# First version of a hand-synchronised five-engine pipeline for linear cross-attention followed by a 4-bit dequantised feed-forward over 16 batches

A Trainium2 kernel in raw Bass, reviewed for correctness before it was run.

## The reference

~~~python
import numpy as np
import jax
import jax.numpy as jnp
def _softmax(x, axis=-1):
    return jax.nn.softmax(x, axis=axis)
def _gelu(x):
    return jax.nn.gelu(x, approximate=True)
def _silu(x):
    return jax.nn.silu(x)
def _sigmoid(x):
    return jax.nn.sigmoid(x)
def _layernorm(x, axis=-1, eps=1e-05):
    m = jnp.mean(x, axis=axis, keepdims=True)
    v = jnp.var(x, axis=axis, keepdims=True)
    return (x - m) / jnp.sqrt(v + eps)
def _scatter_add(tgt, idx, src, axis=0):
    return tgt.at[idx].add(src)
def _segment_sum(src, seg, n):
    return jax.ops.segment_sum(src, seg, n)
kernel_name = 'mk_xattn_ffn_d1_seqx_r4_c453dc'
def setup_inputs(seed: int=0):
    np.random.seed(seed)
    _w = jnp.asarray
    def _rec_inputs():
        import jax
        import jax.numpy as jnp
        _rk = jax.random.key(seed)
        x = -0.0003929 + 0.9999 * jax.random.normal(jax.random.fold_in(_rk, 1), (16, 128, 1024), jnp.float32)
        _lenS = 128 - jax.random.randint(jax.random.fold_in(_rk, 7), (16,), 0, max(1, 128 // 4) + 1, jnp.int32)
        _lenS2 = 128 - jax.random.randint(jax.random.fold_in(_rk, 8), (16,), 0, max(1, 128 // 4) + 1, jnp.int32)
        _ctx_4096P = jax.random.normal(jax.random.fold_in(_rk, 11), (16, 16, 1024), jnp.float32)
        _ctx_4096c = jax.random.dirichlet(jax.random.fold_in(_rk, 511), 0.3 * jnp.ones((16,), jnp.float32), (16, 128))
        _ctx_4096t = jnp.einsum('bsk,bkd->bsd', _ctx_4096c, _ctx_4096P)
        _ctx_4096t = _ctx_4096t * jax.lax.rsqrt(jnp.mean(jnp.square(_ctx_4096t)) + 1e-12) * 0.953939
        ctx_4096 = 2.81802e-05 + 1.00001 * (_ctx_4096t + 0.3 * jax.random.normal(jax.random.fold_in(_rk, 611), (16, 128, 1024), jnp.float32))
        return (x, ctx_4096)
    x, ctx_4096 = _rec_inputs()
    def _L0_xattn_setup():
        import jax, jax.numpy as jnp
        import numpy as np
        DIM = 128
        HEADS = 8
        DIM_HEAD = 64
        HIDDEN = HEADS * DIM_HEAD
        SCALE = DIM_HEAD ** (-0.5)
        key = jax.random.key(seed)
        ks = jax.random.split(key, 9)
        b, n = (8, 1024)
        std = 1.0 / np.sqrt(DIM)
        return {'q': jax.random.normal(ks[0], (b, DIM, n), jnp.float32), 'k': jax.random.normal(ks[1], (b, DIM, n), jnp.float32), 'v': jax.random.normal(ks[2], (b, DIM, n), jnp.float32), 'Wq': jax.random.normal(ks[3], (HIDDEN, DIM), jnp.float32) * std, 'Wk': jax.random.normal(ks[4], (HIDDEN, DIM), jnp.float32) * std, 'Wv': jax.random.normal(ks[5], (HIDDEN, DIM), jnp.float32) * std, 'Wo': jax.random.normal(ks[6], (DIM, HIDDEN), jnp.float32) * (1.0 / np.sqrt(HIDDEN)), 'bo': jax.random.normal(ks[7], (DIM,), jnp.float32) * 0.01, 'g': jnp.ones((1, DIM, 1), jnp.float32)}
    _L0_xattn_all = _L0_xattn_setup()
    _L0_xattn_in = {k: v for k, v in _L0_xattn_all.items() if k in ('Wq', 'Wk', 'Wv', 'Wo', 'bo', 'g')}
    del _L0_xattn_all
    def _L0_ffn_setup():
        import jax, jax.numpy as jnp
        import numpy as np
        B, S, IN, OUT = (4, 512, 1024, 1024)
        def _dequant_weight(qweight, scales, zeros):
            low = qweight & 15
            high = qweight >> 4 & 15
            w_int = jnp.stack([low, high], axis=1).reshape(-1, qweight.shape[1])
            zp = jnp.round(zeros / scales)
            return (w_int.astype(jnp.float32) - zp.T) * scales.T
        key = jax.random.key(seed)
        k_x, k_q, k_s, k_z, k_b = jax.random.split(key, 5)
        x = jax.random.normal(k_x, (B, S, IN), dtype=jnp.float32)
        qweight = jax.random.randint(k_q, (IN // 2, OUT), 0, 64, dtype=jnp.int32)
        scales = jax.random.uniform(k_s, (OUT, 1), minval=0.01, maxval=0.05, dtype=jnp.float32)
        zeros = jax.random.normal(k_z, (OUT, 1), dtype=jnp.float32) * 0.1
        bias = jax.random.normal(k_b, (OUT,), dtype=jnp.float32) * 0.02
        return {'x': x, 'qweight': qweight, 'scales': scales, 'zeros': zeros, 'bias': bias}
    _L0_ffn_all = _L0_ffn_setup()
    _L0_ffn_in = {k: v for k, v in _L0_ffn_all.items() if k in ('qweight', 'scales', 'zeros', 'bias')}
    del _L0_ffn_all
    return {'x': x, 'ctx_4096': ctx_4096, 'L0_xattn_Wq': _L0_xattn_in['Wq'], 'L0_xattn_Wk': _L0_xattn_in['Wk'], 'L0_xattn_Wv': _L0_xattn_in['Wv'], 'L0_xattn_Wo': _L0_xattn_in['Wo'], 'L0_xattn_bo': _L0_xattn_in['bo'], 'L0_xattn_g': _L0_xattn_in['g'], 'L0_ffn_qweight': _L0_ffn_in['qweight'], 'L0_ffn_scales': _L0_ffn_in['scales'], 'L0_ffn_zeros': _L0_ffn_in['zeros'], 'L0_ffn_bias': _L0_ffn_in['bias']}
def reference(x, ctx_4096, L0_xattn_Wq, L0_xattn_Wk, L0_xattn_Wv, L0_xattn_Wo, L0_xattn_bo, L0_xattn_g, L0_ffn_qweight, L0_ffn_scales, L0_ffn_zeros, L0_ffn_bias):
    import jax
    import jax.numpy as jnp
    def _L0_xattn_ref(q, k, v, Wq, Wk, Wv, Wo, bo, g):
        import jax, jax.numpy as jnp
        import numpy as np
        DIM = 128
        HEADS = 8
        DIM_HEAD = 64
        HIDDEN = HEADS * DIM_HEAD
        SCALE = DIM_HEAD ** (-0.5)
        b = q.shape[0]
        qh = jnp.einsum('bcn,oc->bon', q, Wq).reshape(b, HEADS, DIM_HEAD, -1)
        kh = jnp.einsum('bcn,oc->bon', k, Wk).reshape(b, HEADS, DIM_HEAD, -1)
        vh = jnp.einsum('bcn,oc->bon', v, Wv).reshape(b, HEADS, DIM_HEAD, -1)
        qh = jax.nn.softmax(qh, axis=-2) * SCALE
        kh = jax.nn.softmax(kh, axis=-1)
        context = jnp.einsum('bhdn,bhen->bhde', kh, vh)
        out = jnp.einsum('bhde,bhdn->bhen', context, qh)
        out = out.reshape(b, HIDDEN, -1)
        out = jnp.einsum('bcn,oc->bon', out, Wo) + bo[None, :, None]
        norm = jnp.maximum(jnp.sqrt(jnp.sum(out * out, axis=1, keepdims=True)), 1e-12)
        return out / norm * g * np.sqrt(DIM)
    def _L0_ffn_ref(x, qweight, scales, zeros, bias):
        import jax, jax.numpy as jnp
        import numpy as np
        B, S, IN, OUT = (4, 512, 1024, 1024)
        def _dequant_weight(qweight, scales, zeros):
            low = qweight & 15
            high = qweight >> 4 & 15
            w_int = jnp.stack([low, high], axis=1).reshape(-1, qweight.shape[1])
            zp = jnp.round(zeros / scales)
            return (w_int.astype(jnp.float32) - zp.T) * scales.T
        w = _dequant_weight(qweight, scales, zeros)
        y = jnp.einsum('bsi,io->bso', x.astype(jnp.float32), w) + bias
        return y.astype(x.dtype)
    x = x + _L0_xattn_ref(_layernorm(x, axis=-1), ctx_4096, ctx_4096, L0_xattn_Wq, L0_xattn_Wk, L0_xattn_Wv, L0_xattn_Wo, L0_xattn_bo, L0_xattn_g)
    x = x + _L0_ffn_ref(_layernorm(x, axis=-1), L0_ffn_qweight, L0_ffn_scales, L0_ffn_zeros, L0_ffn_bias)
    return x
_drawn_inputs = setup_inputs
def setup_inputs(seed=0):
    import zlib
    import numpy as np
    out = dict(_drawn_inputs(seed))
    spreads = {'L0_xattn_g': (1.0, 0.2)}
    factors = {'L0_ffn_zeros': 8.0, 'L0_ffn_bias': 8.0}
    for name, (base, spread) in spreads.items():
        noise = np.random.default_rng([zlib.crc32(name.encode()), seed]).standard_normal(out[name].shape)
        drawn = base * np.exp(spread * noise) if base else spread * noise
        out[name] = jnp.asarray(drawn.astype(out[name].dtype))
    for name, factor in factors.items():
        out[name] = (out[name] * factor).astype(out[name].dtype)
    return out
~~~

## The kernel

A first version; none has passed the check yet.

The kernel fuses layernorm, linear attention with softmaxed q and k, output projection with channel normalisation, a second layernorm and an int4 feed-forward. It overlaps the feed-forward of batch i-2, the mixing of batch i-1, the projections of batch i and the normalisation of batch i+1 in one trip. Wv and Wo are folded into one matrix per head, and the zero point is applied as a rank-one correction on row sums. Projections use hi/lo float32r splits and the feed-forward uses float16 splits. Explicit semaphores order every engine, with the loop rolled two batches per trip after peeled first trips.

~~~python
from contextlib import ExitStack
import numpy as np
import concourse.bass as bass
from concourse import mybir
F32 = mybir.dt.float32
F32R = mybir.dt.float32r
F16 = mybir.dt.float16
I32 = mybir.dt.int32
ALU = mybir.AluOpType
ACT = mybir.ActivationFunctionType
AX_X = mybir.AxisListType.X
P = 128
BANK = 512
STEPS = 8
LN_EPS = 1e-5
NORM_FLOOR_SQ = 1e-24
ROUND = 1.5 * 2.0 ** 23
def build(nc, x, ctx_in, wq, wk, wv, wo, bo, g, qweight, scales, zeros, bias, out):
    NB, DIM, N = x.shape
    HID = wq.shape[0]
    DH = 64
    HEADS = HID // DH
    HC = HID // P
    TC = N // P
    HALVES = N // BANK
    OUT = qweight.shape[1]
    RC = qweight.shape[0] // P
    assert DIM == P and TC == STEPS and HC == 4 and OUT == N and 2 * RC == TC
    q_scale = DH ** -0.5
    g_scale = float(np.sqrt(DIM))
    with ExitStack() as ctx:
        def sb(name, shape, dt=F32):
            return ctx.enter_context(nc.sbuf_tensor(name, shape, dt))
        def psum(name, shape):
            return ctx.enter_context(nc.psum_tensor(name, shape, F32))
        def sem(name):
            return ctx.enter_context(nc.semaphore(name))
        ident = sb("ident", [P, P])
        ones = sb("ones", [P, 1])
        neg_half = sb("neg_half", [P, TC])
        eps_col = sb("eps_col", [P, 1])
        minus_col = sb("minus_col", [P, 1])
        wq_hi = sb("wq_hi", [P, HID], F32R)
        wq_lo = sb("wq_lo", [P, HID], F32R)
        wk_hi = sb("wk_hi", [P, HID], F32R)
        wk_lo = sb("wk_lo", [P, HID], F32R)
        vo = sb("vo", [P, HEADS * P])
        w_int = sb("w_int", [P, 2, RC, OUT], F16)
        scale_bc = sb("scale_bc", [P, OUT])
        zero_bc = sb("zero_bc", [P, OUT])
        bias_bc = sb("bias_bc", [P, OUT])
        bo_col = sb("bo_col", [P, 1])
        gs_col = sb("gs_col", [P, 1])
        bogs_col = sb("bogs_col", [P, 1])
        x_in = [sb(f"x_in{s}", [P, N]) for s in range(2)]
        c_in = [sb(f"c_in{s}", [P, N]) for s in range(2)]
        x_res = sb("x_res", [P, N])
        xn = sb("xn", [P, N])
        xn_hi = [sb(f"xn_hi{s}", [P, N], F32R) for s in range(2)]
        xn_lo = [sb(f"xn_lo{s}", [P, N], F32R) for s in range(2)]
        c_hi = sb("c_hi", [P, N], F32R)
        c_lo = sb("c_lo", [P, N], F32R)
        c_t = [sb(f"c_t{s}", [P, TC, P]) for s in range(2)]
        stats1 = sb("stats1", [P, 2, 6])
        mv1 = sb("mv1", [P, 2])
        ve1 = sb("ve1", [P, 1])
        rstd1 = sb("rstd1", [P, 1])
        QR = 4
        q_exp = sb("q_exp", [P, QR, HID])
        q_nmax = sb("q_nmax", [P, QR, HEADS])
        q_sum = sb("q_sum", [P, QR, HEADS])
        q_rec = sb("q_rec", [P, QR, HEADS])
        k_exp = sb("k_exp", [P, 2, N])
        k_nmax = sb("k_nmax", [P, HC])
        k_sum = sb("k_sum", [P, 2, HC])
        k_rec = sb("k_rec", [P, HC])
        k_t = sb("k_t", [P, TC, HID])
        q_t = [sb(f"q_t{s}", [P, HC, N]) for s in range(2)]
        m_t = sb("m_t", [P, HID])
        g_t = sb("g_t", [P, HC, P])
        og = sb("og", [P, N])
        sq = sb("sq", [P, N])
        n2 = sb("n2", [P, TC])
        rn = sb("rn", [P, TC])
        att = sb("att", [P, N])
        x2 = sb("x2", [P, N])
        stats2 = sb("stats2", [P, 2, 6])
        mv2 = sb("mv2", [P, 2])
        ve2 = sb("ve2", [P, 1])
        rstd2 = sb("rstd2", [P, 1])
        mr2 = sb("mr2", [P, 1])
        nmr2 = sb("nmr2", [P, 1])
        rs2 = sb("rs2", [P, 1])
        nrs2 = sb("nrs2", [P, 1])
        x2n = sb("x2n", [P, 2, RC * P])
        x2b = sb("x2b", [P, N])
        x2_hi = sb("x2_hi", [P, TC, P], F16)
        x2_lo = sb("x2_lo", [P, TC, P], F16)
        y = sb("y", [P, OUT])
        q_packed = q_t[0][:].bitcast(I32).rearrange("p c n -> p (c n)").rearrange("p (m o) -> p m o", m=RC)
        q_nibble = q_t[1][:].bitcast(I32).rearrange("p c n -> p (c n)").rearrange("p (m o) -> p m o", m=RC)
        k_flat = k_t[:].rearrange("p t h -> p (t h)")
        wq_in = k_flat[:, 0:HID].rearrange("p (k c) -> p k c", k=HC)
        wk_in = k_flat[:, HID:2 * HID].rearrange("p (k c) -> p k c", k=HC)
        wv_in = k_flat[:, 2 * HID:3 * HID].rearrange("p (k c) -> p k c", k=HC)
        wo_in = k_flat[:, 3 * HID:4 * HID]
        wo_t = k_flat[:, 4 * HID:5 * HID].rearrange("p (k o) -> p k o", k=HC)
        wq_tf = k_flat[:, 5 * HID:6 * HID]
        wk_tf = k_flat[:, 6 * HID:7 * HID]
        ps_q = psum("ps_q", [P, BANK])
        ps_k = psum("ps_k", [P, HALVES * BANK])
        ps_tq = psum("ps_tq", [P, BANK])
        ps_tk = psum("ps_tk", [P, BANK])
        ps_m = psum("ps_m", [P, BANK])
        ps_o = [psum(f"ps_o{h}", [P, BANK]) for h in range(2)]
        w_loaded = sem("w_loaded")
        consts_made = sem("consts_made")
        gs_done = sem("gs_done")
        set_dve = sem("set_dve")
        set_pe = sem("set_pe")
        x_loaded = sem("x_loaded")
        c_loaded = sem("c_loaded")
        xres_loaded = sem("xres_loaded")
        y_stored = sem("y_stored")
        stats1_part = sem("stats1_part")
        stats1_done = sem("stats1_done")
        ve1_done = sem("ve1_done")
        rstd1_done = sem("rstd1_done")
        xn_done = sem("xn_done")
        xnhi_done = sem("xnhi_done")
        xnlo_done = sem("xnlo_done")
        chi_done = sem("chi_done")
        clo_done = sem("clo_done")
        q_ready = sem("q_ready")
        k_ready = sem("k_ready")
        qmax_done = sem("qmax_done")
        qsub_done = sem("qsub_done")
        qexp_done = sem("qexp_done")
        qsum_done = sem("qsum_done")
        qrec_done = sem("qrec_done")
        qs_done = sem("qs_done")
        tq_ready = sem("tq_ready")
        tq_moved = sem("tq_moved")
        kmax_done = sem("kmax_done")
        kexp_done = sem("kexp_done")
        tk_ready = sem("tk_ready")
        tk_moved = sem("tk_moved")
        tc_ready = sem("tc_ready")
        tc_moved = sem("tc_moved")
        m_ready = sem("m_ready")
        m_moved = sem("m_moved")
        krec_done = sem("krec_done")
        g_ready = sem("g_ready")
        g_moved = sem("g_moved")
        out_ready = sem("out_ready")
        og_done = sem("og_done")
        sq_done = sem("sq_done")
        n2_ready = sem("n2_ready")
        n2_moved = sem("n2_moved")
        rn_done = sem("rn_done")
        rb_ready = sem("rb_ready")
        att_done = sem("att_done")
        x2_done = sem("x2_done")
        stats2_part = sem("stats2_part")
        stats2_done = sem("stats2_done")
        rstd2_steps = sem("rstd2_steps")
        x2n_done = sem("x2n_done")
        nrs_done = sem("nrs_done")
        x2b_done = sem("x2b_done")
        x2c_done = sem("x2c_done")
        tx_ready = sem("tx_ready")
        x2hi_done = sem("x2hi_done")
        x2lo_done = sem("x2lo_done")
        y_ready = sem("y_ready")
        ymul_done = sem("ymul_done")
        y_done = sem("y_done")
        def upto(eng, semaphore, value):
            if isinstance(value, int) and value <= 0:
                return
            eng.wait_ge(semaphore, value)
        def alone(eng):
            eng.wait_ge(w_loaded, 16)
        FIRST, LAST = -1, NB + 2
        LOOP = (3, NB - 1)
        def pipeline(eng, iteration, end=LOOP[1]):
            def peeled(i):
                iteration(i, i % 2, i + 1 < NB, 0 <= i < NB, 0 <= i - 1 < NB, 0 <= i - 2 < NB)
            for i in range(FIRST, LOOP[0]):
                peeled(i)
            with eng.Fori(LOOP[0], end, 2) as i:
                iteration(i, LOOP[0] % 2, True, True, True, True)
                iteration(i + 1, (LOOP[0] + 1) % 2, True, True, True, True)
            for i in range(end, LAST):
                peeled(i)
        def halves(ap):
            return [ap[:, h * BANK:(h + 1) * BANK] for h in range(HALVES)]
        block = ctx.enter_context(nc.Block())
        @block.sync
        def _(sp):
            for dst, src in (
                (wq_in, wq.rearrange("(k p) c -> p k c", p=P)),
                (wk_in, wk.rearrange("(k p) c -> p k c", p=P)),
                (wv_in, wv.rearrange("(k p) c -> p k c", p=P)),
                (wo_in, wo),
                (bo_col[:], bo.rearrange("(p a) -> p a", a=1)),
                (gs_col[:], g.rearrange("a p b -> (a p) b")),
                (scale_bc[:], scales.rearrange("n a -> a n").to_broadcast([P, OUT])),
                (zero_bc[:], zeros.rearrange("n a -> a n").to_broadcast([P, OUT])),
                (bias_bc[:], bias.rearrange("(a n) -> a n", a=1).to_broadcast([P, OUT])),
                (q_packed, qweight.rearrange("(m p) o -> p m o", p=P)),
            ):
                sp.dma_start(dst, src).then_inc(w_loaded, 16)
            def load(b, s):
                sp.dma_start(x_in[s][:], x[b]).then_inc(x_loaded, 16)
                sp.dma_start(c_in[s][:], ctx_in[b]).then_inc(c_loaded, 16)
            load(0, 0)
            load(1, 1)
            def iteration(i, s, do_n, do_a, do_c, do_f):
                f = i - 2
                if do_c:
                    c = i - 1
                    alone(sp)
                    upto(sp, x2_done, c)
                    sp.dma_start(x_res[:], x[c]).then_inc(xres_loaded, 16)
                if not isinstance(i, int) or 0 <= i < NB - 2:
                    alone(sp)
                    upto(sp, xn_done, i + 1)
                    sp.dma_start(x_in[s][:], x[i + 2]).then_inc(x_loaded, 16)
                    alone(sp)
                    upto(sp, chi_done, i + 1)
                    upto(sp, clo_done, i + 1)
                    alone(sp)
                    upto(sp, tc_ready, 2 * (i + 1))
                    sp.dma_start(c_in[s][:], ctx_in[i + 2]).then_inc(c_loaded, 16)
                if do_f:
                    alone(sp)
                    upto(sp, y_done, 2 * (f + 1))
                    sp.dma_start(out[f], y[:]).then_inc(y_stored, 16)
            pipeline(sp, iteration, end=NB - 3)
            sp.wait_ge(y_stored, 16 * NB)
        @block.gpsimd
        def _(pool):
            nc.gpsimd.memset(ident[:], 0.0).then_inc(consts_made, 1)
            nc.gpsimd.memset(ones[:], 1.0).then_inc(consts_made, 1)
            nc.gpsimd.memset(neg_half[:], -0.5).then_inc(consts_made, 1)
            nc.gpsimd.memset(eps_col[:], LN_EPS).then_inc(consts_made, 1)
            nc.gpsimd.memset(minus_col[:], -1.0).then_inc(consts_made, 1)
            pool.wait_ge(consts_made, 5)
            nc.gpsimd.affine_select(out=ident[:], in_=ident[:], compare_op=ALU.not_equal, fill=1.0,
                                    base=0, pattern=[[-1, P]], channel_multiplier=1).then_inc(consts_made, 1)
            def iteration(i, s, do_n, do_a, do_c, do_f):
                n, a, c, f = i + 1, i, i - 1, i - 2
                def scale_q(j):
                    r = j % QR
                    upto(pool, qrec_done, 8 * a + j + 1)
                    chunk = q_exp[:, r, :].rearrange("p (h d) -> p h d", h=HEADS)
                    rec = q_rec[:, r, :].unsqueeze(2).to_broadcast([P, HEADS, DH])
                    nc.gpsimd.tensor_tensor(chunk, chunk, rec, ALU.mult).then_inc(qs_done, 1)
                for j in range(STEPS):
                    if j == 0 and do_f:
                        upto(pool, n2_moved, f + 1)
                        nc.gpsimd.tensor_tensor(rn[:], n2[:], neg_half[:], ALU.pow).then_inc(rn_done, 1)
                    if j >= 1 and do_a:
                        scale_q(j - 1)
                    if j == 1 and do_f:
                        upto(pool, att_done, 2 * (f + 1))
                        upto(pool, xres_loaded, 16 * (f + 1))
                        upto(pool, x2c_done, f)
                        nc.gpsimd.tensor_tensor(x2[:], att[:], x_res[:], ALU.add).then_inc(x2_done, 1)
                    if j == 2 and do_f:
                        upto(pool, stats2_done, f + 1)
                        nc.gpsimd.tensor_tensor(ve2[:], mv2[:, 1:2], eps_col[:], ALU.add).then_inc(rstd2_steps, 1)
                        upto(pool, rstd2_steps, 4 * f + 1)
                        nc.gpsimd.tensor_tensor(rstd2[:], ve2[:], neg_half[:, 0:1], ALU.pow).then_inc(rstd2_steps, 1)
                        upto(pool, rstd2_steps, 4 * f + 2)
                        nc.gpsimd.tensor_tensor(mr2[:], mv2[:, 0:1], rstd2[:], ALU.mult).then_inc(rstd2_steps, 1)
                        upto(pool, rstd2_steps, 4 * f + 3)
                        nc.gpsimd.tensor_tensor(nmr2[:], mr2[:], minus_col[:], ALU.mult).then_inc(rstd2_steps, 1)
                    if j == 3 and do_f:
                        upto(pool, y_done, 2 * f)
                        upto(pool, x2_done, f + 1)
                        nc.gpsimd.tensor_tensor(x2b[:], x2[:], bias_bc[:], ALU.add).then_inc(x2b_done, 1)
                    if j == 4 and do_n:
                        upto(pool, stats1_done, n + 1)
                        nc.gpsimd.tensor_tensor(ve1[:], mv1[:, 1:2], eps_col[:], ALU.add).then_inc(ve1_done, 1)
                        upto(pool, ve1_done, n + 1)
                        nc.gpsimd.tensor_tensor(rstd1[:], ve1[:], neg_half[:, 0:1], ALU.pow).then_inc(rstd1_done, 1)
                    if j == 5 and do_n:
                        upto(pool, chi_done, n + 1)
                        nc.gpsimd.tensor_tensor(c_lo[:], c_in[1 - s][:], c_hi[:].bitcast(F32),
                                                ALU.subtract).then_inc(clo_done, 1)
                    if j == 7 and do_n:
                        upto(pool, xnhi_done, n + 1)
                        upto(pool, q_ready, 8 * (n - 1))
                        nc.gpsimd.tensor_tensor(xn_lo[1 - s][:], xn[:], xn_hi[1 - s][:].bitcast(F32),
                                                ALU.subtract).then_inc(xnlo_done, 1)
                if do_a:
                    scale_q(STEPS - 1)
            pipeline(pool, iteration)
        @block.scalar
        def _(act):
            act.wait_ge(w_loaded, 160)
            nc.scalar.mul(gs_col[:], gs_col[:], g_scale).then_inc(gs_done, 1)
            def iteration(i, s, do_n, do_a, do_c, do_f):
                n, a, c, f = i + 1, i, i - 1, i - 2
                def exp_k(j):
                    upto(act, kmax_done, 4 * a + j + 1)
                    upto(act, tk_ready, 8 * a + 2 * (j - 2) + 2)
                    nc.scalar.activation(k_exp[:, j % 2, :], ps_k[:], ACT.Exp, bias=k_nmax[:, j:j + 1],
                                         accum_out=k_sum[:, s, j:j + 1]).then_inc(kexp_done, 1)
                def exp_q(j):
                    upto(act, qsub_done, 8 * a + j + 1)
                    nc.scalar.activation(q_exp[:, j % QR, :], q_exp[:, j % QR, :], ACT.Exp).then_inc(qexp_done, 1)
                def move_tq(b, buf, j):
                    upto(act, tq_ready, 8 * b + j + 1)
                    nc.scalar.activation(q_t[buf][:, :, j * P:(j + 1) * P],
                                         ps_tq[:].rearrange("p (c t) -> p c t", c=HC),
                                         ACT.Copy).then_inc(tq_moved, 1)
                def move_tk(k):
                    t0, fc = 4 * (k % 2), k // 2
                    upto(act, tk_ready, 8 * a + k + 1)
                    nc.scalar.activation(k_t[:, t0:t0 + 4, fc * P:(fc + 1) * P],
                                         ps_tk[:].rearrange("p (t c) -> p t c", t=4),
                                         ACT.Copy).then_inc(tk_moved, 1)
                for j in range(STEPS):
                    if j == 0 and do_f:
                        for h in range(HALVES):
                            upto(act, out_ready, 2 * f + h + 1)
                            if h == 0:
                                upto(act, n2_ready, f)
                                upto(act, att_done, 2 * f)
                            nc.scalar.activation(halves(sq)[h], ps_o[h][:], ACT.Square,
                                                 bias=bo_col[:]).then_inc(sq_done, 1)
                            nc.scalar.activation(halves(og)[h], ps_o[h][:], ACT.Identity, bias=bogs_col[:],
                                                 scale=gs_col[:]).then_inc(og_done, 1)
                    if j < HC and do_a:
                        exp_k(j)
                    if do_a:
                        exp_q(j)
                    if j < 2 and do_c:
                        move_tq(c, 1 - s, 6 + j)
                    if j >= 2 and do_a:
                        move_tq(a, s, j - 2)
                    if 2 <= j < 6 and do_a:
                        move_tk(2 * (j - 2))
                        move_tk(2 * (j - 2) + 1)
                    if j == 2 and do_c:
                        upto(act, m_ready, c + 1)
                        nc.scalar.activation(m_t[:], ps_m[:], ACT.Copy).then_inc(m_moved, 1)
                    if j == 3 and do_f:
                        upto(act, rstd2_steps, 4 * (f + 1))
                        upto(act, tx_ready, 2 * f)
                        upto(act, nrs_done, f)
                        nc.scalar.activation(x2n[:], x2[:].rearrange("p (r t) -> p t r", t=2), ACT.Identity,
                                             bias=nmr2[:], scale=rstd2[:], accum_out=rs2[:]).then_inc(x2n_done, 1)
                    if j == 3 and do_a:
                        for h in range(2):
                            upto(act, tc_ready, 2 * a + h + 1)
                            nc.scalar.activation(c_t[s][:, 4 * h:4 * h + 4, :],
                                                 ps_o[h][:].rearrange("p (t c) -> p t c", t=4),
                                                 ACT.Copy).then_inc(tc_moved, 1)
                    if j == 4 and do_f:
                        for h in range(2):
                            upto(act, tx_ready, 2 * f + h + 1)
                            if h == 0:
                                upto(act, y_ready, 2 * f)
                            nc.scalar.activation(x2_hi[:, 4 * h:4 * h + 4, :],
                                                 ps_o[h][:].rearrange("p (t c) -> p t c", t=4),
                                                 ACT.Copy).then_inc(x2hi_done, 1)
                    if j == 4 and do_n:
                        upto(act, c_loaded, 16 * (n + 1))
                        upto(act, k_ready, 8 * n)
                        nc.scalar.activation(c_hi[:], c_in[1 - s][:], ACT.Copy).then_inc(chi_done, 1)
                    if j == 6 and do_n:
                        upto(act, xn_done, n + 1)
                        upto(act, q_ready, 8 * (n - 1))
                        nc.scalar.activation(xn_hi[1 - s][:], xn[:], ACT.Copy).then_inc(xnhi_done, 1)
            pipeline(act, iteration)
        @block.vector
        def _(dve):
            dve.wait_ge(w_loaded, 160)
            steps = [0]
            def then(ins):
                ins.then_inc(set_dve, 1)
                steps[0] += 1
                dve.wait_ge(set_dve, steps[0])
            dve.wait_ge(set_pe, 1)
            for ps, full, hi, lo in ((ps_q, wq_tf, wq_hi, wq_lo), (ps_tq, wk_tf, wk_hi, wk_lo)):
                then(nc.vector.tensor_copy(full, ps[:]))
                then(nc.vector.tensor_copy(hi[:], full))
                then(nc.vector.tensor_tensor(lo[:], full, hi[:].bitcast(F32), ALU.subtract))
            then(nc.vector.tensor_copy(wo_t, ps_tk[:].rearrange("p (k o) -> p k o", k=HC)))
            dve.wait_ge(set_pe, 2)
            then(nc.vector.tensor_copy(vo[:], ps_k[:]))
            dve.wait_ge(gs_done, 1)
            then(nc.vector.tensor_tensor(bogs_col[:], bo_col[:], gs_col[:], ALU.mult))
            then(nc.vector.tensor_scalar(q_nibble, q_packed, 15, None, ALU.bitwise_and))
            then(nc.vector.tensor_copy(w_int[:, 0], q_nibble))
            then(nc.vector.tensor_scalar(q_nibble, q_packed, 4, 15, ALU.logical_shift_right, ALU.bitwise_and))
            then(nc.vector.tensor_copy(w_int[:, 1], q_nibble))
            then(nc.vector.reciprocal(y[:], scale_bc[:]))
            then(nc.vector.tensor_tensor(zero_bc[:], zero_bc[:], y[:], ALU.mult))
            then(nc.vector.tensor_scalar(zero_bc[:], zero_bc[:], ROUND, ROUND, ALU.add, ALU.subtract))
            then(nc.vector.tensor_tensor(zero_bc[:], zero_bc[:], scale_bc[:], ALU.mult))
            def iteration(i, s, do_n, do_a, do_c, do_f):
                n, a, c, f = i + 1, i, i - 1, i - 2
                def max_k(j):
                    upto(dve, k_ready, 8 * a + 2 * j + 2)
                    upto(dve, kexp_done, 4 * (a - 1) + j + 1)
                    nc.vector.tensor_reduce(k_nmax[:, j:j + 1], ps_k[:], op=ALU.max, axis=AX_X,
                                            negate=True).then_inc(kmax_done, 1)
                def shift_q(j):
                    r = j % QR
                    heads = ps_q[:].rearrange("p (h d) -> p h d", h=HEADS)
                    upto(dve, q_ready, 8 * a + j + 1)
                    nc.vector.tensor_reduce(q_nmax[:, r, :], heads, op=ALU.max, axis=AX_X,
                                            negate=True).then_inc(qmax_done, 1)
                    upto(dve, qmax_done, 8 * a + j + 1)
                    upto(dve, tq_ready, 8 * a + j + 1 - QR)
                    nc.vector.tensor_tensor(q_exp[:, r, :].rearrange("p (h d) -> p h d", h=HEADS), heads,
                                            q_nmax[:, r, :].unsqueeze(2).to_broadcast([P, HEADS, DH]),
                                            ALU.add).then_inc(qsub_done, 1)
                def sum_q(j):
                    r = j % QR
                    upto(dve, qexp_done, 8 * a + j + 1)
                    nc.vector.tensor_reduce(q_sum[:, r, :], q_exp[:, r, :].rearrange("p (h d) -> p h d", h=HEADS),
                                            op=ALU.add, axis=AX_X).then_inc(qsum_done, 1)
                    upto(dve, qsum_done, 8 * a + j + 1)
                    upto(dve, qs_done, 8 * a + j + 1 - QR)
                    nc.vector.reciprocal(q_rec[:, r, :], q_sum[:, r, :]).then_inc(qrec_done, 1)
                for j in range(STEPS):
                    if j == 0 and do_f:
                        upto(dve, n2_ready, f + 1)
                        upto(dve, rn_done, f)
                        nc.vector.tensor_scalar(n2[:], ps_tk[:, 0:TC], NORM_FLOOR_SQ, None,
                                                ALU.max).then_inc(n2_moved, 1)
                    if j < HC and do_a:
                        max_k(j)
                    if do_a:
                        shift_q(j)
                    if j >= 1 and do_a:
                        sum_q(j - 1)
                    if j == 1 and do_f:
                        for h in range(HALVES):
                            upto(dve, rb_ready, 2 * f + h + 1)
                            upto(dve, og_done, 2 * f + h + 1)
                            upto(dve, x2_done, f)
                            nc.vector.tensor_tensor(halves(att)[h], halves(og)[h], ps_o[h][:],
                                                    ALU.mult).then_inc(att_done, 1)
                    if j == 2 and do_f:
                        upto(dve, x2_done, f + 1)
                        upto(dve, rstd2_steps, 4 * f)
                        for h in range(HALVES):
                            nc.vector.bn_stats(stats2[:, h, :], halves(x2)[h]).then_inc(stats2_part, 1)
                        alone(dve)
                        upto(dve, stats2_part, 2 * (f + 1))
                        nc.vector.bn_aggr(mv2[:], stats2[:].rearrange("p a b -> p (a b)")).then_inc(stats2_done, 1)
                    if j == 3 and do_c:
                        upto(dve, kexp_done, 4 * (c + 1))
                        nc.vector.reciprocal(k_rec[:], k_sum[:, 1 - s, :]).then_inc(krec_done, 1)
                        upto(dve, krec_done, 2 * c + 1)
                        nc.vector.tensor_scalar(k_rec[:], k_rec[:], q_scale, None, ALU.mult).then_inc(krec_done, 1)
                        upto(dve, krec_done, 2 * c + 2)
                        upto(dve, g_ready, c + 1)
                        nc.vector.tensor_tensor(g_t[:], ps_m[:].rearrange("p (c o) -> p c o", c=HC),
                                                k_rec[:].unsqueeze(2).to_broadcast([P, HC, P]),
                                                ALU.mult).then_inc(g_moved, 1)
                    if j == 3 and do_n:
                        upto(dve, x_loaded, 16 * (n + 1))
                        upto(dve, ve1_done, n)
                        upto(dve, xn_done, n)
                        for h in range(HALVES):
                            nc.vector.bn_stats(stats1[:, h, :], halves(x_in[1 - s])[h]).then_inc(stats1_part, 1)
                        alone(dve)
                        upto(dve, stats1_part, 2 * (n + 1))
                        nc.vector.bn_aggr(mv1[:], stats1[:].rearrange("p a b -> p (a b)")).then_inc(stats1_done, 1)
                    if j == 4 and do_f:
                        for h in range(2):
                            upto(dve, x2hi_done, 2 * f + h + 1)
                            nc.vector.tensor_tensor(x2_lo[:, 4 * h:4 * h + 4, :],
                                                    ps_o[h][:].rearrange("p (t c) -> p t c", t=4),
                                                    x2_hi[:, 4 * h:4 * h + 4, :],
                                                    ALU.subtract).then_inc(x2lo_done, 1)
                    if j == 5 and do_f:
                        upto(dve, x2n_done, f + 1)
                        nc.vector.tensor_scalar(nrs2[:], rs2[:], -1.0, None, ALU.mult).then_inc(nrs_done, 1)
                        upto(dve, nrs_done, f + 1)
                        upto(dve, x2b_done, f + 1)
                        nc.vector.scalar_tensor_tensor(out=x2b[:], in0=zero_bc[:], scalar=nrs2[:], in1=x2b[:],
                                                       op0=ALU.mult, op1=ALU.add).then_inc(x2c_done, 1)
                    if j == 5 and do_n:
                        upto(dve, rstd1_done, n + 1)
                        upto(dve, xnlo_done, n)
                        nc.vector.tensor_scalar(xn[:], x_in[1 - s][:], mv1[:, 0:1], rstd1[:], ALU.subtract,
                                                ALU.mult).then_inc(xn_done, 1)
                    if j >= 6 and do_f:
                        h = j - 6
                        upto(dve, y_ready, 2 * f + h + 1)
                        if h == 0:
                            upto(dve, y_stored, 16 * f)
                        nc.vector.tensor_tensor(halves(y)[h], ps_m[:], halves(scale_bc)[h],
                                                ALU.mult).then_inc(ymul_done, 1)
                        upto(dve, ymul_done, 2 * f + h + 1)
                        upto(dve, x2c_done, f + 1)
                        nc.vector.tensor_tensor(halves(y)[h], halves(y)[h], halves(x2b)[h],
                                                ALU.add).then_inc(y_done, 1)
                if do_a:
                    sum_q(STEPS - 1)
            pipeline(dve, iteration)
        @block.tensor
        def _(pe):
            pe.wait_ge(w_loaded, 160)
            pe.wait_ge(consts_made, 6)
            for w, ps in ((wq_in, ps_q), (wk_in, ps_tq)):
                for c in range(HC):
                    nc.tensor.transpose(ps[:, c * P:(c + 1) * P], w[:, c, :], ident[:])
            for c in range(HC):
                last = nc.tensor.transpose(ps_tk[:, c * P:(c + 1) * P], wo_in[:, c * P:(c + 1) * P], ident[:])
            last.then_inc(set_pe, 1)
            pe.wait_ge(set_dve, 7)
            for h in range(HEADS):
                rows = slice(DH * (h % 2), DH * (h % 2) + DH)
                last = nc.tensor.matmul(ps_k[:, h * P:(h + 1) * P], wv_in[rows, h // 2, :], wo_t[rows, h // 2, :],
                                        start=True, stop=True)
            last.then_inc(set_pe, 1)
            pe.wait_ge(set_dve, 17)
            def iteration(i, s, do_n, do_a, do_c, do_f):
                n, a, c, f = i + 1, i, i - 1, i - 2
                def three(ps, lhs_hi, lhs_lo, rhs_hi, rhs_lo):
                    nc.tensor.matmul(ps, lhs_lo, rhs_hi, start=True, stop=False)
                    nc.tensor.matmul(ps, lhs_hi, rhs_lo, start=False, stop=False)
                    return nc.tensor.matmul(ps, lhs_hi, rhs_hi, start=False, stop=True)
                def project_k(j):
                    fc = slice(j * P, (j + 1) * P)
                    if j == 0:
                        upto(pe, chi_done, a + 1)
                        upto(pe, clo_done, a + 1)
                    upto(pe, kexp_done, 4 * a + j)
                    for h in range(HALVES):
                        three(halves(ps_k)[h], wk_hi[:, fc], wk_lo[:, fc], halves(c_hi)[h],
                              halves(c_lo)[h]).then_inc(k_ready, 1)
                def project_q(j):
                    tc = slice(j * P, (j + 1) * P)
                    if j == 0:
                        upto(pe, xnhi_done, a + 1)
                        upto(pe, xnlo_done, a + 1)
                    upto(pe, qsub_done, 8 * a + j)
                    three(ps_q[:], xn_hi[s][:, tc], xn_lo[s][:, tc], wq_hi[:], wq_lo[:]).then_inc(q_ready, 1)
                def transpose_q(b, j):
                    upto(pe, qs_done, 8 * b + j + 1)
                    upto(pe, tq_moved, 8 * b + j)
                    for fc in range(HC):
                        last = nc.tensor.transpose(ps_tq[:, fc * P:(fc + 1) * P],
                                                   q_exp[:, j % QR, fc * P:(fc + 1) * P], ident[:])
                    last.then_inc(tq_ready, 1)
                def transpose_k(k):
                    upto(pe, kexp_done, 4 * a + k // 2 + 1)
                    upto(pe, tk_moved, 8 * a + k)
                    for t in range(4):
                        tok = (4 * (k % 2) + t) * P
                        last = nc.tensor.transpose(ps_tk[:, t * P:(t + 1) * P],
                                                   k_exp[:, (k // 2) % 2, tok:tok + P], ident[:])
                    last.then_inc(tk_ready, 1)
                def mix_m(t0, t1):
                    if t0 == 0:
                        upto(pe, tk_moved, 8 * (c + 1))
                        upto(pe, tc_moved, 2 * (c + 1))
                        upto(pe, ymul_done, 2 * (c - 1))
                    for t in range(t0, t1):
                        last = nc.tensor.matmul(ps_m[:], c_t[1 - s][:, t, :], k_t[:, t, :], start=(t == 0),
                                                stop=(t == TC - 1))
                    if t1 == TC:
                        last.then_inc(m_ready, 1)
                def mix_g():
                    upto(pe, m_moved, c + 1)
                    for h in range(HEADS):
                        rows = slice(DH * (h % 2), DH * (h % 2) + DH)
                        last = nc.tensor.matmul(ps_m[rows, (h // 2) * P:(h // 2 + 1) * P],
                                                m_t[:, h * DH:(h + 1) * DH], vo[:, h * P:(h + 1) * P],
                                                start=True, stop=True)
                    last.then_inc(g_ready, 1)
                def mix_out(k0, k1):
                    for k in range(k0, k1):
                        h, fc = k // HC, k % HC
                        if k == 0:
                            upto(pe, g_moved, c + 1)
                            upto(pe, tq_moved, 8 * (c + 1))
                        if fc == 0:
                            if do_a:
                                upto(pe, tc_moved, 2 * a + h + 1)
                            if do_f:
                                upto(pe, x2lo_done, 2 * f + h + 1)
                        last = nc.tensor.matmul(ps_o[h][:], g_t[:, fc, :], halves_q(h)[:, fc, :], start=(fc == 0),
                                                stop=(fc == HC - 1))
                        if fc == HC - 1:
                            last.then_inc(out_ready, 1)
                def halves_q(h):
                    return q_t[1 - s][:, :, h * BANK:(h + 1) * BANK]
                def feed_forward(h, k0, k1):
                    for k in range(k0, k1):
                        if k == 0:
                            if h == 0:
                                upto(pe, x2hi_done, 2 * (f + 1))
                                upto(pe, x2lo_done, 2 * (f + 1))
                                if do_c:
                                    upto(pe, g_moved, c + 1)
                            else:
                                upto(pe, ymul_done, 2 * f + 1)
                        w = halves(w_int[:, k // RC, k % RC, :])[h]
                        nc.tensor.matmul(ps_m[:], x2_lo[:, k, :], w, start=(k == 0), stop=False)
                        last = nc.tensor.matmul(ps_m[:], x2_hi[:, k, :], w, start=False, stop=(k == TC - 1))
                    if k1 == TC:
                        last.then_inc(y_ready, 1)
                for j in range(STEPS):
                    if j == 0 and do_f:
                        upto(pe, sq_done, 2 * (f + 1))
                        upto(pe, tk_moved, 8 * (f + 2) if do_c else 0)
                        for t in range(TC):
                            last = nc.tensor.matmul(ps_tk[:, t:t + 1], sq[:, t * P:(t + 1) * P], ones[:],
                                                    start=True, stop=True)
                        last.then_inc(n2_ready, 1)
                    if j < HC and do_a:
                        project_k(j)
                    if do_a:
                        project_q(j)
                    if j < 2 and do_c:
                        transpose_q(c, 6 + j)
                    if j >= 2 and do_a:
                        transpose_q(a, j - 2)
                    if 2 <= j < 6 and do_a:
                        if j == 2 and do_f:
                            upto(pe, n2_moved, f + 1)
                        transpose_k(2 * (j - 2))
                        transpose_k(2 * (j - 2) + 1)
                    if j < 2 and do_c:
                        mix_m(4 * j, 4 * j + 4)
                    if j == 1 and do_f:
                        upto(pe, rn_done, f + 1)
                        upto(pe, og_done, 2 * (f + 1))
                        for t in range(TC):
                            last = nc.tensor.transpose(ps_o[t // 4][:, (t % 4) * P:(t % 4 + 1) * P],
                                                       rn[:, t:t + 1].to_broadcast([P, P]), ident[:])
                            if t % 4 == 3:
                                last.then_inc(rb_ready, 1)
                    if j == 2 and do_a:
                        for h in range(2):
                            if do_f:
                                upto(pe, att_done, 2 * f + h + 1)
                            for t in range(4):
                                tok = (4 * h + t) * P
                                last = nc.tensor.transpose(ps_o[h][:, t * P:(t + 1) * P],
                                                           c_in[s][:, tok:tok + P], ident[:])
                            last.then_inc(tc_ready, 1)
                    if j == 3 and do_c:
                        mix_g()
                    if j == 4 and do_f:
                        upto(pe, x2n_done, f + 1)
                        for h in range(2):
                            if do_a:
                                upto(pe, tc_moved, 2 * a + h + 1)
                            for m in range(RC):
                                last = nc.tensor.transpose(ps_o[h][:, m * P:(m + 1) * P],
                                                           x2n[:, h, m * P:(m + 1) * P], ident[:])
                            last.then_inc(tx_ready, 1)
                    if j >= 5:
                        if do_f:
                            if j == 5:
                                feed_forward(0, 0, TC)
                            if j == 6:
                                feed_forward(1, 0, TC // 2)
                            if j == 7:
                                feed_forward(1, TC // 2, TC)
                        if do_c:
                            mix_out(3 * (j - 5), min(3 * (j - 5) + 3, 2 * HC))
            pipeline(pe, iteration)
_INS = ["x", "ctx_4096", "L0_xattn_Wq", "L0_xattn_Wk", "L0_xattn_Wv", "L0_xattn_Wo", "L0_xattn_bo", "L0_xattn_g",
        "L0_ffn_qweight", "L0_ffn_scales", "L0_ffn_zeros", "L0_ffn_bias"]
def kernel(**inputs):
    import concourse.bacc as bacc
    from concourse.bass_utils import run_bass_kernel_spmd
    nc = bacc.Bacc("TRN2", target_bir_lowering=False, num_devices=1)
    arrays, args = {}, []
    for name in _INS:
        a = np.ascontiguousarray(inputs[name])
        arrays[f"in_{name}"] = a
        args.append(nc.dram_tensor(f"in_{name}", a.shape, mybir.dt.from_np(a.dtype), kind="ExternalInput").ap())
    out = nc.dram_tensor("out_x", inputs["x"].shape, F32, kind="ExternalOutput").ap()
    build(nc, *args, out)
    r = run_bass_kernel_spmd(nc, [arrays], core_ids=[0])
    return r.results[0]["out_x"]
~~~

## The check

The check is the build for the chip, then a run in the instruction-level simulator with its race detector on. The run must end, and the outputs must be finite and agree with the reference within bounds. The ways it can end:

A. it passes
B. a data race: two accesses to the same memory (SBUF, PSUM or DRAM) that nothing orders, a PSUM bank conflict among them
C. a semaphore race: a wait that different increments can meet, or an increment or clear that is not ordered with a wait and can change what the wait sees
D. deadlock or hang: instructions wait on each other for ever, whether the build finds the cycle, the simulator stops, or the run times out
E. NaN or inf turns up in an output or on the way
F. wrong values: finite, but they differ from the reference by more than the check allows
G. a read of memory that was never written or still holds another tile's data, or an access out of bounds
H. the build refuses the kernel: no space, an operand or instruction that the hardware rules do not allow, or a check of the builder such as low-precision accumulation
I. the chip stops the program with an error

## The review, before the run

**Space.** The large SBUF tensors total about 201,200 bytes per partition plus under 1 KB of small ones, below the roughly 208 KiB usable. PSUM is exactly 8 banks: `ps_q`, `ps_k` (2), `ps_tq`, `ps_tk`, `ps_m`, `ps_o` (2).

**Setup.** DVE makes 7 counted steps before `pe.wait_ge(set_dve, 7)` and 17 in all, which matches the second wait. The staging aliases in `k_t` and `q_t` are rewritten only after PE passes 17. Safe.

**Algebra.** These agree with the reference:
- `vo` per head, `g_t` scaled by `k_rec`, and the norm by `pow -0.5`.
- The even/odd split of `x2n` against low/high nibbles, and rounding by `ROUND`.

**k path, trip i=0 (a=0), the dangerous place.** `ps_tk` is one bank, and each 128-row chunk of k needs two transposes through it.
- PE at j=2 runs `transpose_k(0)` then `transpose_k(1)`. Each waits `upto(pe, tk_moved, 8 * a + k)`, so the second needs tk_moved ≥ 1.
- The only increment of `tk_moved` is in ACT's `move_tk`. ACT calls it first at j=2, under `if 2 <= j < 6 and do_a`.
- ACT at j=2 begins with `exp_k(2)`. It reuses k_exp slot 0 and waits `upto(act, tk_ready, 8 * a + 2 * (j - 2) + 2)`, which is tk_ready ≥ 2.
- tk_ready is 1 after `transpose_k(0)`. It reaches 2 only after `transpose_k(1)`.

ACT therefore waits for `transpose_k(1)`, which waits for `move_tk(0)`. That call stands later in ACT's own in-order stream, behind `exp_k(2)`. The value 2 is positive, so `upto` does emit the wait.

Both engines do reach this point:
- `project_k(2)` needs kexp_done ≥ 2. `exp_k(0)` and `exp_k(1)` supply that, since their tk_ready thresholds are -2 and 0 and are skipped.
- `transpose_q(0, 0)` needs qs_done ≥ 1. `exp_q(0)`, `sum_q(0)` and `scale_q(0)` supply that before any of them depends on ACT's j=2.
- `max_k(2)` can finish, so the kmax wait in `exp_k(2)` is met and only the tk_ready wait holds ACT.

No other engine increments either semaphore. The cycle closes in the first trip that has `do_a`, well before the rolled loop. Two `ps_tk` banks would open it, as would draining the earlier chunk's first transpose before `exp_k(2)`.

**Input loads.** `load(0, 0)` and `load(1, 1)` both increment `x_loaded` and `c_loaded` while in flight. DVE then waits `x_loaded` ≥ 16 for batch 0. The page "DMA: Bandwidth & Descriptors" of the Trainium skill says such a count can be filled partly by the later transfer and asks for one semaphore per in-flight slot. The same overlap recurs for each batch. `alone(sp)` waits `w_loaded` ≥ 16 while ten loads share it, although no data hangs on that wait. If the detector reports this during the run, it comes before the stall, because DVE's first `x_loaded` wait is in trip -1.

**Stores and residual.** `xres_loaded` and `y_stored` have at most one transfer in flight each. Counts end at 256. Safe.

**Trip counts.** SP rolls 3..12 and peels 13..17, so x[15] is loaded at i=13. The other engines roll 3..14 and peel 15..17. The f stage reaches 15. Safe.

**PSUM accumulation.** `three`, `mix_m`, `mix_out` and `feed_forward` each own their bank from start to stop. Single-matmul groups share banks harmlessly. The `vo` matmuls alternate row tiles 0 and 64 into one `ps_k` bank. That is a chip hazard by the page "PSUM — Partial Sum Buffer", but less likely to be what stops this run.

**Operand legality.** `ALU.pow` on Pool touches SBUF only. The float32r operands are written as float32r. The broadcast transpose of `rn` is unusual but plausible.

**Least trust.** The tk_ready wait in `exp_k` set against the single-bank `transpose_k`/`move_tk` handshake.

Chances: A 2%, B 5%, C 14%, D 67%, E 1%, F 1%, G 1%, H 8%, I 1%.
Forecast: D.

## The result

The version failed with a semaphore race.

~~~text
SemaphoreRace: SP (I-67) waits for semaphore $100 w_loaded >= 16, which can be met by SP (I-52) (incremented it to 16) and also by SP (I-61) (incremented it to 160): on hardware the wait may pass after either.
~~~

## The repair

A later version passed the same check. Against the failing version:

~~~diff
--- before.py
+++ after.py
@@ -118,8 +118,8 @@
         gs_done = sem("gs_done")
         set_dve = sem("set_dve")
         set_pe = sem("set_pe")
-        x_loaded = sem("x_loaded")
-        c_loaded = sem("c_loaded")
+        x_loaded = [sem(f"x_loaded{s}") for s in range(2)]
+        c_loaded = [sem(f"c_loaded{s}") for s in range(2)]
         xres_loaded = sem("xres_loaded")
         y_stored = sem("y_stored")
         stats1_part = sem("stats1_part")
@@ -178,8 +178,13 @@
             if isinstance(value, int) and value <= 0:
                 return
             eng.wait_ge(semaphore, value)
-        def alone(eng):
-            eng.wait_ge(w_loaded, 16)
+        def loads(b, s):
+            return 8 * (b - s) + 16
+        def upto_alone(eng, semaphore, value):
+            if not isinstance(value, int):
+                value = eng.snap(value)
+                eng.wait_ge(w_loaded, 160)
+            upto(eng, semaphore, value)
         FIRST, LAST = -1, NB + 2
         LOOP = (3, NB - 1)
         def pipeline(eng, iteration, end=LOOP[1]):
@@ -211,30 +216,25 @@
             ):
                 sp.dma_start(dst, src).then_inc(w_loaded, 16)
             def load(b, s):
-                sp.dma_start(x_in[s][:], x[b]).then_inc(x_loaded, 16)
-                sp.dma_start(c_in[s][:], ctx_in[b]).then_inc(c_loaded, 16)
+                sp.dma_start(x_in[s][:], x[b]).then_inc(x_loaded[s], 16)
+                sp.dma_start(c_in[s][:], ctx_in[b]).then_inc(c_loaded[s], 16)
             load(0, 0)
             load(1, 1)
             def iteration(i, s, do_n, do_a, do_c, do_f):
                 f = i - 2
                 if do_c:
                     c = i - 1
-                    alone(sp)
-                    upto(sp, x2_done, c)
+                    upto_alone(sp, x2_done, c)
                     sp.dma_start(x_res[:], x[c]).then_inc(xres_loaded, 16)
                 if not isinstance(i, int) or 0 <= i < NB - 2:
-                    alone(sp)
-                    upto(sp, xn_done, i + 1)
-                    sp.dma_start(x_in[s][:], x[i + 2]).then_inc(x_loaded, 16)
-                    alone(sp)
-                    upto(sp, chi_done, i + 1)
-                    upto(sp, clo_done, i + 1)
-                    alone(sp)
-                    upto(sp, tc_ready, 2 * (i + 1))
-                    sp.dma_start(c_in[s][:], ctx_in[i + 2]).then_inc(c_loaded, 16)
+                    upto_alone(sp, xn_done, i + 1)
+                    sp.dma_start(x_in[s][:], x[i + 2]).then_inc(x_loaded[s], 16)
+                    upto_alone(sp, chi_done, i + 1)
+                    upto_alone(sp, clo_done, i + 1)
+                    upto_alone(sp, tc_ready, 2 * (i + 1))
+                    sp.dma_start(c_in[s][:], ctx_in[i + 2]).then_inc(c_loaded[s], 16)
                 if do_f:
-                    alone(sp)
-                    upto(sp, y_done, 2 * (f + 1))
+                    upto_alone(sp, y_done, 2 * (f + 1))
                     sp.dma_start(out[f], y[:]).then_inc(y_stored, 16)
             pipeline(sp, iteration, end=NB - 3)
             sp.wait_ge(y_stored, 16 * NB)
@@ -333,6 +333,9 @@
                                                  bias=bo_col[:]).then_inc(sq_done, 1)
                             nc.scalar.activation(halves(og)[h], ps_o[h][:], ACT.Identity, bias=bogs_col[:],
                                                  scale=gs_col[:]).then_inc(og_done, 1)
+                    if 2 <= j < 6 and do_a:
+                        move_tk(2 * (j - 2))
+                        move_tk(2 * (j - 2) + 1)
                     if j < HC and do_a:
                         exp_k(j)
                     if do_a:
@@ -341,9 +344,6 @@
                         move_tq(c, 1 - s, 6 + j)
                     if j >= 2 and do_a:
                         move_tq(a, s, j - 2)
-                    if 2 <= j < 6 and do_a:
-                        move_tk(2 * (j - 2))
-                        move_tk(2 * (j - 2) + 1)
                     if j == 2 and do_c:
                         upto(act, m_ready, c + 1)
                         nc.scalar.activation(m_t[:], ps_m[:], ACT.Copy).then_inc(m_moved, 1)
@@ -368,7 +368,7 @@
                                                  ps_o[h][:].rearrange("p (t c) -> p t c", t=4),
                                                  ACT.Copy).then_inc(x2hi_done, 1)
                     if j == 4 and do_n:
-                        upto(act, c_loaded, 16 * (n + 1))
+                        upto(act, c_loaded[1 - s], loads(n, 1 - s))
                         upto(act, k_ready, 8 * n)
                         nc.scalar.activation(c_hi[:], c_in[1 - s][:], ACT.Copy).then_inc(chi_done, 1)
                     if j == 6 and do_n:
@@ -391,7 +391,8 @@
                 then(nc.vector.tensor_tensor(lo[:], full, hi[:].bitcast(F32), ALU.subtract))
             then(nc.vector.tensor_copy(wo_t, ps_tk[:].rearrange("p (k o) -> p k o", k=HC)))
             dve.wait_ge(set_pe, 2)
-            then(nc.vector.tensor_copy(vo[:], ps_k[:]))
+            then(nc.vector.tensor_copy(vo[:].rearrange("p (k q o) -> p q k o", q=2, o=P),
+                                       ps_k[:].rearrange("p (q k o) -> p q k o", q=2, o=P)))
             dve.wait_ge(gs_done, 1)
             then(nc.vector.tensor_tensor(bogs_col[:], bo_col[:], gs_col[:], ALU.mult))
             then(nc.vector.tensor_scalar(q_nibble, q_packed, 15, None, ALU.bitwise_and))
@@ -438,8 +439,25 @@
                         max_k(j)
                     if do_a:
                         shift_q(j)
+                    if j == 2 and do_f:
+                        upto(dve, x2_done, f + 1)
+                        upto(dve, rstd2_steps, 4 * f)
+                        for h in range(HALVES):
+                            nc.vector.bn_stats(stats2[:, h, :], halves(x2)[h]).then_inc(stats2_part, 1)
+                        upto(dve, stats2_part, 2 * (f + 1))
+                    if j == 3 and do_n:
+                        upto(dve, x_loaded[1 - s], loads(n, 1 - s))
+                        upto(dve, ve1_done, n)
+                        upto(dve, xn_done, n)
+                        for h in range(HALVES):
+                            nc.vector.bn_stats(stats1[:, h, :], halves(x_in[1 - s])[h]).then_inc(stats1_part, 1)
+                        upto(dve, stats1_part, 2 * (n + 1))
                     if j >= 1 and do_a:
                         sum_q(j - 1)
+                    if j == 2 and do_f:
+                        nc.vector.bn_aggr(mv2[:], stats2[:].rearrange("p a b -> p (a b)")).then_inc(stats2_done, 1)
+                    if j == 3 and do_n:
+                        nc.vector.bn_aggr(mv1[:], stats1[:].rearrange("p a b -> p (a b)")).then_inc(stats1_done, 1)
                     if j == 1 and do_f:
                         for h in range(HALVES):
                             upto(dve, rb_ready, 2 * f + h + 1)
@@ -447,14 +465,6 @@
                             upto(dve, x2_done, f)
                             nc.vector.tensor_tensor(halves(att)[h], halves(og)[h], ps_o[h][:],
                                                     ALU.mult).then_inc(att_done, 1)
-                    if j == 2 and do_f:
-                        upto(dve, x2_done, f + 1)
-                        upto(dve, rstd2_steps, 4 * f)
-                        for h in range(HALVES):
-                            nc.vector.bn_stats(stats2[:, h, :], halves(x2)[h]).then_inc(stats2_part, 1)
-                        alone(dve)
-                        upto(dve, stats2_part, 2 * (f + 1))
-                        nc.vector.bn_aggr(mv2[:], stats2[:].rearrange("p a b -> p (a b)")).then_inc(stats2_done, 1)
                     if j == 3 and do_c:
                         upto(dve, kexp_done, 4 * (c + 1))
                         nc.vector.reciprocal(k_rec[:], k_sum[:, 1 - s, :]).then_inc(krec_done, 1)
@@ -465,15 +475,6 @@
                         nc.vector.tensor_tensor(g_t[:], ps_m[:].rearrange("p (c o) -> p c o", c=HC),
                                                 k_rec[:].unsqueeze(2).to_broadcast([P, HC, P]),
                                                 ALU.mult).then_inc(g_moved, 1)
-                    if j == 3 and do_n:
-                        upto(dve, x_loaded, 16 * (n + 1))
-                        upto(dve, ve1_done, n)
-                        upto(dve, xn_done, n)
-                        for h in range(HALVES):
-                            nc.vector.bn_stats(stats1[:, h, :], halves(x_in[1 - s])[h]).then_inc(stats1_part, 1)
-                        alone(dve)
-                        upto(dve, stats1_part, 2 * (n + 1))
-                        nc.vector.bn_aggr(mv1[:], stats1[:].rearrange("p a b -> p (a b)")).then_inc(stats1_done, 1)
                     if j == 4 and do_f:
                         for h in range(2):
                             upto(dve, x2hi_done, 2 * f + h + 1)
@@ -520,7 +521,8 @@
             pe.wait_ge(set_dve, 7)
             for h in range(HEADS):
                 rows = slice(DH * (h % 2), DH * (h % 2) + DH)
-                last = nc.tensor.matmul(ps_k[:, h * P:(h + 1) * P], wv_in[rows, h // 2, :], wo_t[rows, h // 2, :],
+                at = (h % 2) * BANK + (h // 2) * P
+                last = nc.tensor.matmul(ps_k[:, at:at + P], wv_in[rows, h // 2, :], wo_t[rows, h // 2, :],
                                         start=True, stop=True)
             last.then_inc(set_pe, 1)
             pe.wait_ge(set_dve, 17)
@@ -619,19 +621,20 @@
                             last = nc.tensor.matmul(ps_tk[:, t:t + 1], sq[:, t * P:(t + 1) * P], ones[:],
                                                     start=True, stop=True)
                         last.then_inc(n2_ready, 1)
+                    if 2 <= j < 6 and do_a:
+                        if j == 2 and do_f:
+                            upto(pe, n2_moved, f + 1)
+                        transpose_k(2 * (j - 2))
                     if j < HC and do_a:
                         project_k(j)
+                    if 2 <= j < 6 and do_a:
+                        transpose_k(2 * (j - 2) + 1)
                     if do_a:
                         project_q(j)
                     if j < 2 and do_c:
                         transpose_q(c, 6 + j)
                     if j >= 2 and do_a:
                         transpose_q(a, j - 2)
-                    if 2 <= j < 6 and do_a:
-                        if j == 2 and do_f:
-                            upto(pe, n2_moved, f + 1)
-                        transpose_k(2 * (j - 2))
-                        transpose_k(2 * (j - 2) + 1)
                     if j < 2 and do_c:
                         mix_m(4 * j, 4 * j + 4)
                     if j == 1 and do_f:
~~~

## Which parts matter

Each of these was run through the same check:

- only the part of the repair at lines 450 to 476 (from `if j == 2 and do_f:`) of the failing version: failed with a semaphore race, as before
- only the part of the repair at lines 523 to 634 (from `last = nc.tensor.matmul(ps_k[:, h * P:(h + 1) * P], wv_in[rows, h // 2`) of the failing version: failed with a semaphore race, as before
- the repair without its part at lines 394 to 443 (from `then(nc.vector.tensor_copy(vo[:], ps_k[:]))`) of the failing version: deadlocked ("DeadlockException: Deadlock detected! / simulate(): machine quiescent with 50 timeline(s) still parked — deadlock: /   core 0 I-1211: parked on SemWait { wait: SyncWait { sync_type: semaphore, id: 114, ant_name: Some("rstd1_done"), wait_mode: sem_ge_imm, wait_value: Some(1), wait_reg: None }, receive_overhead_ns: 7 }")
- the repair without its part at lines 523 to 634 (from `last = nc.tensor.matmul(ps_k[:, h * P:(h + 1) * P], wv_in[rows, h // 2`) of the failing version: failed with a data race ("PsumBankConflict: PSUM bank conflict (core 0): PE WRITE(ps_k) and the earlier PE WRITE(ps_k) both use PSUM bank 1, partitions 0-31, and nothing orders them: the earlier instruction is PE instruction #13 and engine PE is only synchronized with PE instructions through #12. PSUM collision: two Tensor Engine matmuls from different row tiles (stationary operands at SBUF partitions 0 and 64, tiling mode 64x128) write the same PSUM bank quadrant (partitions 0-127 and 0-127) without ordering. The PE array runs different row tiles of one tiling mode concurrently;")

## Why

**The fault.** SP issues ten setup loads with `sp.dma_start(dst, src).then_inc(w_loaded, 16)`. They carry `w_loaded` in steps of 16 to 160, and SP waits for none of them before going on. The helper `alone` then does `eng.wait_ge(w_loaded, 16)`.

A value of 16 is a partial count on a semaphore with ten transfers in flight, so it does not say which load is done. The message says this: the wait can be met by I-52, which brought the semaphore to 16, and also by I-61, which brought it to 160. The two numbers are nine apart, which fits the first and tenth load of that loop.

**Why it comes first.** SP's trip -1 emits nothing: `do_c` and `do_f` are false and `0 <= i < NB - 2` fails. At trip 0 the first thing is `alone(sp)`, ahead of `upto(sp, xn_done, i + 1)`. So the first wait SP meets after its setup and batch loads is the ambiguous one.

DVE also calls `alone`, but only after `dve.wait_ge(w_loaded, 160)`, which needs all ten increments. The run with only the part at lines 450 to 476, which drops both `alone(dve)` calls, failed as before. Those calls are not the cause.

**What removes it.** `upto_alone` replaces `alone` on SP. In the peeled trips, where the value is an `int`, no `w_loaded` wait remains, so the reported wait is gone. Inside the rolled loop the wait is for 160, the total, which only all ten loads together can reach.

Nothing SP does afterwards depended on the old wait. Its later transfers are ordered by `xn_done`, `chi_done`, `clo_done`, `tc_ready`, `x2_done` and `y_done`; the first `x_res` load, whose `x2_done` target is 0, gets no wait of its own and needs none, because nothing has used `x_res` yet. For `w_loaded` the change therefore makes the wait unambiguous rather than repairing a wrong order of data. No run applies these lines alone, but both runs that keep them and leave out another part get past the semaphore race.

**Other faults the repair treats:**
- `x_loaded` and `c_loaded` become one semaphore per slot, with targets from `loads`: 16, 32, and so on. In the failing version two loads in flight shared each. No run isolates this.
- Without lines 523 to 634 the check reports a PSUM bank conflict between the Wv·Wo matmuls of row tiles 0 and 64 in `ps_k`. `at = (h % 2) * BANK + (h // 2) * P` gives each row tile its own bank, and the new `vo` copy restores the head order.
- On ACT at j=2, `exp_k(2)` stands before `move_tk(0)` and waits for `tk_ready` ≥ 2. On PE, `transpose_k(0)` stands before `transpose_k(1)`, which supplies the second increment and waits for `tk_moved` ≥ 1. Only `move_tk(0)` gives that, so by the code each waits for the other. The repair puts `move_tk` before `exp_k`. No run shows this stall; not run.

**The half-moved statistics.** The repair without lines 394 to 443 deadlocks on `rstd1_done`. That part adds `bn_stats` and `bn_aggr` back at their new place, while lines 450 to 476 remove the old ones. With only the removal, `stats1_done` is never incremented, Pool never computes `rstd1`, and DVE parks. This deadlock comes from cutting a move in two and is not one of the original faults.

**Not settled.** Changing 16 to 160 in `alone` should silence this one message (not run). By the code and the run without lines 523 to 634, the other faults would remain. The evidence does not show whether `x_loaded` would be reported next, nor why the checker names the tenth load rather than the second.

## On a chip

The reported wait itself should do no harm on a chip: by the code, passing it early releases no data, since each later SP transfer has its own wait, except the first `x_res` load, which writes memory that nothing has used yet. The neighbouring pattern on `x_loaded` and `c_loaded` could do harm. The Trainium skill's page "DMA: Bandwidth & Descriptors" says that when two DMAs in flight share a semaphore, the later one can fill the count before the earlier has landed, and stale data was measured.

## The review in hindsight

The review named the cause but chose another letter. It wrote: "`alone(sp)` waits `w_loaded` ≥ 16 while ten loads share it, although no data hangs on that wait." It gave C 14% and D 67%. The unchecked assumption seems to have been that a wait guarding no data would probably not be reported. The checker objects to the ambiguity itself.

The order was also readable beforehand. SP has no earlier wait, so it reaches `alone(sp)` at its trip 0 directly after issuing loads, long before ACT and PE reach j=2. The review even said a report "comes before the stall", but argued this from DVE's `x_loaded` wait instead of from SP's own stream.

The `exp_k(2)` against `transpose_k(1)` cycle is real by the code, and the repair reorders those lines, but it lies later. The row-tile conflict in `ps_k` was called "less likely to be what stops this run". It is not the first failure, but the run without lines 523 to 634 shows that the check does stop on it.

## What to carry to other kernels

For every wait on a semaphore shared by several DMAs in flight, ask whether the value is the full total of what has been issued. A partial count can be a semaphore race to the checker even when no data depends on it, as here. Give each in-flight buffer slot its own semaphore, as the DMA page asks. When several faults are found, ask which engine reaches its fault with the fewest waits before it; that fault is the first candidate to be reported.
